# A change to a kernel

A Trainium2 kernel in raw Bass. Each change is traced through the code before it is run; then its result is given, and at the end why.

## The inputs

From the reference program:

~~~python
kernel_name = 'mk_adj_preln_d2_adj_r2_984c3d'
~~~

The reference program's inputs, by name, type and shape:

~~~text
x: float32 [32, 256, 128]
adj: float32 [256, 256]
L0_gnn_W1: float32 [256, 128]
L0_gnn_b1: float32 [256]
L0_gnn_g1: float32 [256]
L0_gnn_be1: float32 [256]
L0_gnn_W2: float32 [128, 256]
L0_gnn_b2: float32 [128]
L0_gnn_g2: float32 [128]
L0_gnn_be2: float32 [128]
L1_gnn_Wg0: float32 [128, 128]
L1_gnn_bg0: float32 [128]
L1_gnn_Wg1: float32 [128, 128]
L1_gnn_bg1: float32 [128]
L1_gnn_Wih: float32 [4, 512, 128]
L1_gnn_Whh: float32 [4, 512, 128]
L1_gnn_bih: float32 [4, 512]
L1_gnn_bhh: float32 [4, 512]
~~~

## The kernel

This version passes the check below. Parts that the changes do not touch are left out, as marked.

~~~python
import concourse.bass as bass
from concourse import mybir
from contextlib import ExitStack
F32 = mybir.dt.float32
F32R = mybir.dt.float32r
ALU = mybir.AluOpType
ACT = mybir.ActivationFunctionType
AX = mybir.AxisListType
P = 128
KIB = 1024
def gnn_lstm_kernel(nc, x, adj, W1, b1, g1, be1, W2, b2, g2, be2,
                    Wg0, bg0, Wg1, bg1, Wih, Whh, bih, bhh, out):
    B, N, D = x.shape
    TT = N // P
    HH = W1.shape[0] // P
    GB = 4
    NG = B // GB
    GC = GB * N
    BANK = 512
    CHUNKS = NG // 2
    CB = 2 * GB
    SKIP = Wih.shape[0]
    GATES = Wih.shape[1] // P
    RG = TT * GB
    EPS = 1e-5
    R_B1, R_G1, R_BE1 = 0, HH, 2 * HH
    R_B2, R_G2, R_BE2 = 3 * HH, 3 * HH + 1, 3 * HH + 2
    R_BIH = 3 * HH + 3
    R_BHH = R_BIH + SKIP * GATES
    R_BG = R_BHH + SKIP * GATES
    ROWS = R_BG + 2
    ctx = ExitStack()
    with ctx:
# ... lines 34 to 41 left out
        NMAT = 2 * SKIP - 1
# ... lines 43 to 46 left out
        z1 = at("z1", [P, HH, NG, GC], F32, AT_Z)
        h_hi = at("h_hi", [P, CHUNKS, CB * N], F32R, AT_Z)
        h_lo = at("h_lo", [P, CHUNKS, CB * N], F32R, AT_Z + 32 * KIB)
        z2 = at("z2", [P, NG, GC], F32, AT_Z2)
        agg_hi = at("agg_hi", [P, 2, GC], F32R, AT_Z2)
        agg_lo = at("agg_lo", [P, 2, GC], F32R, AT_Z2 + 8 * KIB)
# ... lines 53 to 55 left out
        raw_2 = at("raw_2", [P, HH * P], F32, AT_Z2 + 28 * KIB)
        raw_g = at("raw_g", [P, 2, D], F32, AT_Z2 + 29 * KIB)
        raw_v = at("raw_v", [ROWS, D], F32, AT_Z2 + 31 * KIB)
        normed2 = at("normed2", [P, 2, TT, GB, D], F32, AT_Z2)
        w1_hi = at("w1_hi", [P, HH, P], F32R, AT_Z2 + 22 * KIB)
        w1_lo = at("w1_lo", [P, HH, P], F32R, AT_Z2 + 23 * KIB)
        adj_t = at("adj_t", [P, TT, N], F32, AT_Z2 + 24 * KIB)
        mid_hi = at("mid_hi", [P, CHUNKS, BANK], F32R, AT_Z2)
        mid_lo = at("mid_lo", [P, CHUNKS, BANK], F32R, AT_Z2 + 8 * KIB)
        cell = at("cell", [P, CHUNKS, BANK], F32, AT_Z2 + 16 * KIB)
# ... lines 66 to 68 left out
        wl_hi = at("wl_hi", [P, NMAT, GATES, P], F32R, AT_WL)
        wl_lo = at("wl_lo", [P, NMAT, GATES, P], F32R, AT_WL + NMAT * 2 * KIB)
        normed = at("normed", [P, 2, TT, GB, D], F32, AT_Y)
        y_col = at("y_col", [P, 2, GC], F32, AT_Y)
        s_hi = at("s_hi", [P, 2, GC], F32R, AT_S)
        s_lo = at("s_lo", [P, 2, GC], F32R, AT_S + 8 * KIB)
        r_hi = at("r_hi", [P, 2, GC], F32R, AT_R)
        r_lo = at("r_lo", [P, 2, GC], F32R, AT_R + 8 * KIB)
        gate = at("gate", [P, SLOTS, GATES, BANK], F32, AT_Y)
        st1 = at("st1", [P, HH, 2 * NG, 6], F32, AT_R + 15 * KIB)
        st2 = at("st2", [P, 2 * NG, 6], F32, AT_Y)
        w2_t = at("w2_t", [P, HH, P], F32, AT_R + 14 * KIB)
        raw_a = at("raw_a", [P, TT, N], F32, AT_Z + 48 * KIB)
        a_norm = at("a_norm", [P, TT, N], F32, AT_Z + 50 * KIB)
        raw_1 = at("raw_1", [P, HH, D], F32, AT_Z + 52 * KIB)
        ahat_t = at("ahat_t", [P, TT, N], F32, AT_Z + 54 * KIB)
        lnst1 = at("lnst1", [P, CHUNKS, 2 * RG, 6], F32, AT_Z + 60 * KIB)
        lnt1 = at("lnt1", [P, CHUNKS, 6, 2 * RG], F32, AT_Z + 62 * KIB)
        w1_t = at("w1_t", [P, HH, P], F32, AT_Z + 56 * KIB)
        s_t = at("s_t", [P, 2, GC], F32, AT_S)
        agg_t = at("agg_t", [P, 2, GC], F32, AT_Z2)
        raw_l = at("raw_l", [P, NMAT, GATES, D], F32, AT_R)
# ... lines 91 to 95 left out
        ident = sb("ident", [P, P])
# ... lines 97 to 102 left out
        vec = sb("vec", [P, ROWS])
        lbias = sb("lbias", [P, SKIP * GATES])
        mv = sb("mv", [P, 3, 2])
        sc_a = sb("sc_a", [P, 3])
        sh_a = sb("sh_a", [P, 3])
        deg = sb("deg", [P, 5, TT])
        bnt = sb("bnt", [P, 4, HH])
# ... lines 110 to 113 left out
        rstd1 = sb("rstd1", [P, CHUNKS, 2 * RG])
        shift1 = sb("shift1", [P, CHUNKS, 2 * RG])
        rstd = sb("rstd", [P, 2, RG])
        shift = sb("shift", [P, 2, RG])
        ps = ctx.enter_context(nc.psum_tensor("ps", [P, 8, BANK], F32))
        def both(first):
            return ps[:, first:first + 2, :].rearrange("p a c -> p (a c)")
        def sem(name):
            return ctx.enter_context(nc.semaphore(name))
        ld_adj, ld_w1, ld_w, ld_vec, ld_lstm = (sem(n) for n in ("ld_adj", "ld_w1", "ld_w", "ld_vec", "ld_lstm"))
        EARLY = 3
        LOADS = [(0, GB // 2), (GB // 2, GB // 2), (GB, GB)] + [(c * CB, CB) for c in range(1, CHUNKS)]
        ld_x = [sem(f"ld_x{n}") for n in range(len(LOADS))]
        BATCHES = [(g * GB, GB) for g in range(EARLY, 4)] + [(c * CB, CB) for c in range(2, CHUNKS)]
        FIRST_STATS = 2 * EARLY + len(BATCHES)
        FIRST_TILES = NG + EARLY
        FIRST_TAILS = NG - EARLY
        const_ready = sem("const_ready")
        adj_ps, adj_sb = sem("adj_ps"), sem("adj_sb")
        sums_ps = sem("sums_ps")
# ... lines 134 to 139 stand in the diff
        rs_ps = sem("rs_ps")
        rs_read = sem("rs_read")
        whole_bank = sem("whole_bank")
        seeded_1, seeded_2 = sem("seeded_1"), sem("seeded_2")
        ident_ready = sem("ident_ready")
        wl_ps, wl_head, wl_done = sem("wl_ps"), sem("wl_head"), sem("wl_done")
        step = sem("step")
        pstep = sem("pstep")
        var_ready, root_ready = sem("var_ready"), sem("root_ready")
        st_ready, stat_ready = sem("st_ready"), sem("stat_ready")
# ... lines 150 to 155 stand in the diff
        y_ready, y_ps, x1_ready = sem("y_ready"), sem("y_ps"), sem("x1_ready")
        n_ready, n_head, n_tail = sem("n_ready"), sem("n_head"), sem("n_tail")
        agg2_ps, agg2_head, agg2_tail = (sem(n) for n in ("agg2_ps", "agg2_head", "agg2_tail"))
        r_ps, r_head, r_tail = sem("r_ps"), sem("r_head"), sem("r_tail")
        u_ps, u_head, u_tail = sem("u_ps"), sem("u_head"), sem("u_tail")
        h_ps, h_head, h_tail = sem("h_ps"), sem("h_head"), sem("h_tail")
        gates_ps = sem("gates_ps")
        gates_sb = sem("gates_sb")
        c_ready, tc_ready, h_done = sem("c_ready"), sem("tc_ready"), sem("h_done")
        even_ready, odd_ready = sem("even_ready"), sem("odd_ready")
        out_ps, row_ready = sem("out_ps"), sem("row_ready")
        out_done = sem("out_done")
        ACT_TILES = RG // 4
        HB = GB // 2
        def half_rows(v, h):
            return v.rearrange("p (t b) -> p t b", b=GB)[:, :, h * HB:(h + 1) * HB]
        def half_tiles(v, h):
            return v[:, :, h * HB:(h + 1) * HB, :]
        def batch_rows(first, graphs):
            return slice(first % CB // GB * RG, (first % CB + graphs) // GB * RG)
        def half_of_group(v, h):
            return half_tiles(v.rearrange("p (t b d) -> p t b d", t=TT, b=GB), h)
        STEPS = []
        for w in range(1, SKIP + 1):
            windows = N // w
            parts = -(-windows * CB // BANK)
            for part in range(parts):
                first, end = (-(-windows * k // parts) for k in (part, part + 1))
                for s in range(w):
                    STEPS.append((w, s, first, end - first))
# ... lines 186 to 209 left out
        final_unit = (CHUNKS - 1, LAST)
        UNIT, PIECE, ROW_BANK = {}, {}, {}
# ... lines 212 to 232 left out
        def gate_half_at(f, half):
            return GATE_AT[UNIT[final_unit], f] + half * GATES
        def columns(half):
            return slice(half * (BANK // 2), (half + 1) * (BANK // 2))
# ... lines 237 to 240 left out
        def cell_of(c, n):
            w, s, first, count = STEPS[n]
            if w == 1:
                return gate[:, UNIT[c, n] % SLOTS, 0, 0:count * CB]
            return cell[:, c, 0:count * CB]
        def of_group(t, i, k):
            return t[:, i, :].rearrange("p (t b) -> p t b", b=CB)[:, :, k * GB:(k + 1) * GB]
        def by_node(bank):
            return both(bank).rearrange("p (b t) -> p t b", b=GB)
        def seq(t, c, w, s, first, count):
            v = t[:, c, :].rearrange("p (t b) -> p t b", b=CB)
            lo = first * w + s
            return v[:, lo:lo + (count - 1) * w + 1:w, :]
# ... lines 254 to 256 left out
        def _(sp):
            def load_x(n):
                first, graphs = LOADS[n]
                sp.dma_start(x_row[:, first:first + graphs, :, :],
                             x[first:first + graphs, :, :].rearrange("b (p t) d -> p b t d", t=TT)).then_inc(ld_x[n], 16)
# ... lines 262 to 270 left out
            for w in range(SKIP):
                sp.dma_start(raw_l[:, w, :, :], Wih[w].rearrange("(q p) d -> p q d", p=P)).then_inc(ld_lstm, 16)
            for w in range(1, SKIP):
                sp.dma_start(raw_l[:, SKIP + w - 1, :, :], Whh[w].rearrange("(q p) d -> p q d", p=P)).then_inc(ld_lstm, 16)
            for row, v in ((R_B1, b1), (R_G1, g1), (R_BE1, be1)):
                sp.dma_start(raw_v[row:row + HH, :], v.rearrange("(k p) -> k p", p=P)).then_inc(ld_vec, 16)
            for row, v in ((R_B2, b2), (R_G2, g2), (R_BE2, be2)):
                sp.dma_start(raw_v[row:row + 1, :], v.rearrange("(k p) -> k p", p=P)).then_inc(ld_vec, 16)
            for row, v in ((R_BG, bg0), (R_BG + 1, bg1)):
                sp.dma_start(raw_v[row:row + 1, :], v.rearrange("(k p) -> k p", p=P)).then_inc(ld_vec, 16)
            for row, v in ((R_BIH, bih), (R_BHH, bhh)):
                sp.dma_start(raw_v[row:row + SKIP * GATES, :], v.rearrange("w (q p) -> (w q) p", p=P)).then_inc(ld_vec, 16)
# ... lines 283 to 289 left out
        def _(pool):
            pool.memset(ident[:, :], 0.0).then_inc(const_ready, 1)
# ... lines 292 to 297 left out
            links = {"value": 0}
            def link(instruction):
                links["value"] = links["value"] + 1
                instruction.then_inc(pstep, 1)
                pool.wait_ge(pstep, links["value"])
# ... lines 303 to 305 left out
            def layernorm_stats(n, stats, temps, rstd_, shift_):
# ... lines 307 to 315 left out
                link(pool.tensor_scalar(v4, both_, 4.0 / D, 4.0 * EPS, ALU.mult, ALU.add))
                link(pool.tensor_tensor(v4, v4, sq, ALU.add))
                link(pool.tensor_tensor(half_r, v4, powers[:, 0:v4.shape[-1]], ALU.pow))
# ... lines 319 to 333 left out
            for g in range(EARLY):
                c, k = divmod(g, 2)
                rows = slice(k * RG, (k + 1) * RG)
                for h in range(2):
# ... lines 338 to 341 left out
                    link(pool.tensor_tensor(root_, v, minus_half, ALU.pow))
# ... lines 343 to 351 left out
            for n, (first, graphs) in enumerate(BATCHES):
                c, rows = first // CB, batch_rows(first, graphs)
                half_r, v4, less_mean2 = (lnt1[:, c, t, rows] for t in (2, 4, 5))
                pool.wait_ge(st_ready, 2 * EARLY + n + 1)
                link(pool.tensor_tensor(half_r, v4, powers[:, 0:v4.shape[-1]], ALU.pow))
                pool.tensor_tensor(shift1[:, c, rows], less_mean2, half_r, ALU.mult)
                pool.tensor_scalar(rstd1[:, c, rows], half_r, 2.0, None, ALU.mult).then_inc(stat_ready, 1)
                pool.wait_ge(stat_ready, 2 * EARLY + n + 1)
                for g in range(first // GB, (first + graphs) // GB):
                    rows = slice(g % 2 * RG, (g % 2 + 1) * RG)
                    normalise(normed, EARLY + g, g, rstd1[:, c, rows], shift1[:, c, rows], max(0, g - 2 - EARLY + 1))
            root(1, bnt[:, 1, 0:HH], bnt[:, 0, 0:HH])
            root(2, bnt[:, 1, 0:1], bnt[:, 0, 0:1])
            for h in range(2):
# ... lines 366 to 368 left out
                link(pool.tensor_tensor(root_, v, minus_half, ALU.pow))
# ... lines 370 to 376 left out
            for g in range(1, NG):
# ... lines 378 to 381 left out
        def _(pe):
# ... lines 383 to 386 left out
            def aggregate(k, a_hi, a_lo, done, graphs=range(GB)):
                for b in graphs:
                    for m in range(TT):
                        rows = slice((m * GB + b) * D, (m * GB + b + 1) * D)
# ... lines 391 to 393 left out
            def early_aggregate(g):
                k = g % 2
                for h in range(2):
# ... lines 397 to 399 left out
                    for b in range(h * HB, (h + 1) * HB):
                        for m in range(TT):
                            rows = slice((m * GB + b) * D, (m * GB + b + 1) * D)
# ... lines 403 to 405 left out
            def early_product(g):
                for c in range(2):
                    cols = slice(c * BANK, (c + 1) * BANK)
                    pe.wait_ge(early_sb, 2 * g + c + 1)
                    for hh in range(HH):
                        if g:
                            pe.wait_ge(z1_sb, 2 * (g - 1) + hh + 1)
                        last = pe.matmul(ps[:, 4 + 2 * hh + c, :], w1_t[:, hh, :], agg_t[:, g % 2, cols],
                                         start=True, stop=True)
                        if c:
                            last.then_inc(z1_ps, 1)
            def weights_1(g, hh, c):
                cols = slice(c * BANK, (c + 1) * BANK)
                return three(ps[:, 4 + 2 * hh + c, :], w1_hi[:, hh, :], w1_lo[:, hh, :],
                             agg_hi[:, g % 2, cols], agg_lo[:, g % 2, cols], True, True)
            def aggregate_1(g):
                pe.wait_ge(n_tail, g - EARLY + 1)
                if g - 2 < EARLY:
                    pe.wait_ge(early_sb, 2 * (g - 2) + 2)
                else:
                    pe.wait_ge(agg_tail, g - 2 - EARLY + 1)
                aggregate(g % 2, ahat_hi, ahat_lo, agg_ps)
            def first_product(g):
                pe.wait_ge(agg_tail, g - EARLY + 1)
                for hh in range(HH):
                    pe.wait_ge(z1_sb, 2 * (g - 1) + hh + 1)
# ... lines 432 to 437 stand in the diff
                for n in range(TT):
                    last = pe.matmul(ps[:, 7, t:t + 1], raw_a[:, n, t:N:TT], ones[:, 0:1], start=n == 0, stop=n == TT - 1)
            last.then_inc(sums_ps, 1)
            for m in range(TT):
                for n in range(TT):
                    last = pe.transpose(ps[:, 0, m * N + n * P:m * N + (n + 1) * P],
                                        raw_a[:, n, m:N:TT], ident[:, :])
            last.then_inc(adj_ps, 1)
            pe.wait_ge(scaled, 1)
            for m in range(TT):
                for n in range(TT):
                    last = pe.transpose(ps[:, 4 + m, n * P:(n + 1) * P],
                                        a_norm[:, n, m:N:TT], ident[:, :])
                last.then_inc(ahat_ps, 1)
            pe.wait_ge(ld_w1, 16)
            for k in range(HH):
                last = pe.transpose(ps[:, 6, k * P:(k + 1) * P], raw_1[:, k, :], ident[:, :])
            last.then_inc(w1_ps, 1)
            pe.wait_ge(ahat_whole, TT)
            pe.wait_ge(adj_sb, 1)
            early_aggregate(0)
            pe.wait_ge(w1_whole, 1)
            for g in range(1, EARLY):
                early_product(g - 1)
                early_aggregate(g)
            pe.wait_ge(ahat_ready, 1)
            pe.wait_ge(w1_ready, 1)
            aggregate_1(EARLY)
            early_product(EARLY - 1)
# ... lines 467 to 476 stand in the diff
            last.then_inc(w2_ps, 1)
# ... lines 478 to 507 stand in the diff
                                     start=hh == 0, stop=hh == HH - 1, skip_group_check=True)
                last.then_inc(z2_ps, 1)
            pe.wait_ge(wl_done, 4)
            transpose_lstm(4, NMAT - 4)
            def rows_again(k, bank):
                for t in range(TT):
                    for b in range(GB):
                        last = pe.transpose(ps[:, bank + t, b * D:(b + 1) * D],
                                            y_col[:, k, b * N + t:(b + 1) * N:TT], ident[:, :])
                last.then_inc(y_ps, 1)
            for h in range(2):
                pe.wait_ge(y_ready, h + 1)
                for t in range(TT):
                    for b in range(HB):
                        first = (h * HB + b) * N + t
                        last = pe.transpose(ps[:, 4 + h, (t * HB + b) * D:(t * HB + b + 1) * D],
                                            y_col[:, 0, first:first + N - t:TT], ident[:, :])
                last.then_inc(y_ps, 1)
            pe.wait_ge(y_ready, 3)
            pe.wait_ge(z2_sb, 2 + NG)
# ... lines 528 to 531 left out
            pe.wait_ge(wl_done, NMAT)
# ... lines 533 to 547 left out
            def first_weights(i, k):
                pe.wait_ge(seeded_1, 2 * i + k + 1)
                for c in range(2):
                    pe.wait_ge(agg2_tail, 2 * (2 * i + k) + c + 1)
                    dst = ps[:, 4 + 2 * k + c, :]
                    cols = slice(c * BANK, (c + 1) * BANK)
                    three(dst, wg_hi[:, 0, :], wg_lo[:, 0, :], s_hi[:, k, cols], s_lo[:, k, cols],
                          False, True).then_inc(r_ps, 1)
            def second_weights(i, k, rows_too):
                if rows_too:
                    pe.wait_ge(x1_ready, 2 * i + 5 + k + 1)
                for n in range(GB * TT):
                    if n % 4 == 0:
                        pe.wait_ge(r_tail, 2 * (2 * i + k) + n // 4 + 1)
                    cols = slice(n // TT * N + n % TT, (n // TT + 1) * N, TT)
                    dst = ps[:, 2 * k + n // 4, (n % 4) * P:(n % 4 + 1) * P]
                    pe.matmul(dst, r_hi[:, k, cols], wg_hi[:, 1, :], start=True, stop=False, skip_group_check=True)
                    pe.matmul(dst, r_hi[:, k, cols], wg_lo[:, 1, :], start=False, stop=False, skip_group_check=True)
                    last = pe.matmul(dst, r_lo[:, k, cols], wg_hi[:, 1, :], start=False, stop=True, skip_group_check=True)
                    if n % 4 == 3:
                        last.then_inc(u_ps, 1)
            def second_aggregate(i, k):
                pe.wait_ge(seeded_2, 2 * i + k + 1)
                for b in range(GB):
                    if b % 2 == 0:
                        pe.wait_ge(u_tail, 2 * (2 * i + k) + b // 2 + 1)
                    for m in range(TT):
                        cols = slice(b * N + m * P, b * N + (m + 1) * P)
                        last = three(ps[:, 4 + 2 * k + b // 2, (b % 2) * N:(b % 2 + 1) * N],
                                     s_hi[:, k, cols], s_lo[:, k, cols],
# ... lines 578 to 613 left out
            for i in range(1, CHUNKS):
                graph_layers(i, i < CHUNKS - 2, i == 1)
            def last_unit():
                c, n = final_unit
                w, s, first, count = STEPS[n]
                x_hi, x_lo = (seq(t, c, w, s, first, count) for t in (h_hi, h_lo))
                for half in range(2):
                    graphs = slice(half * GB, (half + 1) * GB)
                    for f in (0, 2, 3, 1):
                        bank_free(half_bank(f, half))
                        three(ps[:, half_bank(f, half), 0:BANK // 2], wl_hi[:, w - 1, f, :], wl_lo[:, w - 1, f, :],
# ... lines 625 to 633 left out
            def unit(c, n, within):
                w, s, first, count = STEPS[n]
                u = UNIT[c, n]
                cols = count * CB
                x_hi, x_lo = (seq(t, c, w, s, first, count) for t in (h_hi, h_lo))
                if w == 1:
                    pe.wait_ge(h_tail, 2 + (2 * c + 2 if u < 2 else NG))
                    if u == 1:
                        pe.wait_ge(h_tail, 2 + NG - 1)
# ... lines 643 to 692 left out
        def _(act):
            def normalise(dst, n, i, k, rstd_, shift_, tiles):
                for m in range(RG - tiles, RG):
                    t, b = divmod(m, GB)
                    last = act.activation(dst[:, k, t, b, :], x_row[:, i * CB + (k * GB + b), t, :], ACT.Identity,
                                          bias=shift_[:, m:m + 1], scale=rstd_[:, m:m + 1])
# ... lines 699 to 704 left out
            def rows_head(src, n, k):
                act.wait_ge(n_ready, n + 1)
                act.activation(s_hi[:, k, :], src[:, k, :, :, :].rearrange("p t b d -> p (t b d)"),
                               ACT.Relu).then_inc(n_head, 1)
            def early_rows(g, h):
# ... lines 710 to 714 left out
                for b in range(h * HB, (h + 1) * HB):
                    m = k * RG + GB + b
                    last = act.activation(normed[:, k, 1, b, :], x_row[:, g * GB + b, 1, :], ACT.Identity,
                                          bias=shift1[:, c, m:m + 1], scale=rstd1[:, c, m:m + 1])
                last.then_inc(n_act, 1)
            def early_rows_out(g, h):
# ... lines 721 to 725 left out
                act.activation(half_of_group(s_t[:, k, :], h), half_tiles(normed[:, k, :, :, :], h),
                               ACT.Relu).then_inc(n_head, 1)
            def early_aggregate_out(g, h):
                cols = slice(h * BANK, (h + 1) * BANK)
                act.wait_ge(early_ps, 2 * g + h + 1)
                act.activation(agg_t[:, g % 2, cols], ps[:, 2 * (g % 2) + h, :], ACT.Copy).then_inc(early_sb, 1)
            def aggregate_head(g):
                act.wait_ge(agg_ps, g - EARLY + 1)
                act.activation(agg_hi[:, g % 2, :], both(2 * (g % 2)), ACT.Copy).then_inc(agg_head, 1)
            def hidden(g):
                for hh in range(HH):
                    act.wait_ge(z1_ps, 2 * g + hh + 1)
                    act.activation(z1[:, hh, g, :], both(4 + 2 * hh), ACT.Copy).then_inc(z1_sb, 1)
            def next_rows_1(g):
                c, k = divmod(g, 2)
                batch = [n for n, (first, graphs) in enumerate(BATCHES) if first <= g * GB < first + graphs][0]
                act.wait_ge(stat_ready, 2 * EARLY + batch + 1)
                if g - 2 < EARLY:
                    act.wait_ge(n_head, 2 * (g - 2) + 2)
                else:
                    act.wait_ge(n_tail, g - 2 - EARLY + 1)
                rows = slice(k * RG, (k + 1) * RG)
                normalise(normed, EARLY + g, c, k, rstd1[:, c, rows], shift1[:, c, rows], ACT_TILES)
                if g - 2 < EARLY:
                    act.wait_ge(early_ps, 2 * (g - 2) + 2)
                else:
                    act.wait_ge(agg_ps, g - 2 - EARLY + 1)
                rows_head(normed, EARLY + g, k)
            act.wait_ge(adj_ps, 1)
            for m in range(TT):
                last = act.activation(adj_t[:, m, :].rearrange("p (j s) -> p s j", s=TT),
                                      ps[:, 0, m * N:(m + 1) * N].rearrange("p (s j) -> p s j", s=TT), ACT.Copy)
# ... lines 758 to 760 left out
            act.activation(ahat_t[:, 0, :].rearrange("p (j s) -> p s j", s=TT),
                           ps[:, 4, 0:N].rearrange("p (s j) -> p s j", s=TT), ACT.Identity,
                           scale=dinv[:, 0:1]).then_inc(ahat_whole, 1)
# ... lines 764 to 767 left out
            act.activation(w1_t[:, :, :].rearrange("p k c -> p (k c)"), ps[:, 6, 0:HH * P], ACT.Copy).then_inc(w1_whole, 1)
# ... lines 769 to 775 left out
            act.activation(w1_hi[:, :, :], w1_t[:, :, :], ACT.Copy).then_inc(w1_head, 1)
            act.wait_ge(ahat_whole, TT)
            act.activation(ahat_hi[:, :, :], ahat_t[:, :, :], ACT.Copy).then_inc(ahat_head, 1)
            for g in range(2, EARLY):
                hidden(g - 2)
                for h in range(2):
                    early_rows(g, h)
                    early_aggregate_out(g - 1, h)
                    early_rows_out(g, h)
            hidden(EARLY - 2)
            next_rows_1(EARLY)
            for h in range(2):
                early_aggregate_out(EARLY - 1, h)
            next_rows_1(EARLY + 1)
            for g in range(EARLY, NG):
                aggregate_head(g)
                if g == EARLY:
                    hidden(g - 1)
                if g + 2 < NG:
# ... lines 795 to 811 stand in the diff
            act.activation(z2[:, NG - 1, :], both(6), ACT.Copy).then_inc(z2_sb, 1)
            act.wait_ge(bn2_ready, 1)
            def batchnormed(i, k):
                if i:
                    act.wait_ge(y_ps, 2 * i + k)
                if 2 * i + k == NG - 1:
                    act.wait_ge(z2_sb, 2 + NG)
                act.activation(y_col[:, k, :], z2[:, 2 * i + k, :], ACT.Identity,
                               bias=sh_a[:, 2:3], scale=sc_a[:, 2:3]).then_inc(y_ready, 1)
            def tanh_c(c, n):
                w, s, first, count = STEPS[n]
                u, cols = UNIT[c, n], count * CB
                act.wait_ge(c_ready, u + 1)
                act.activation(gate[:, u % SLOTS, 2, 0:cols], cell_of(c, n), ACT.Tanh).then_inc(tc_ready, 1)
            def last_gates_in(before):
                c, n = final_unit
                u, w = UNIT[c, n], STEPS[n][0]
                act.wait_ge(h_done, u - SLOTS + 1)
                g_ = gate[:, u % SLOTS, :, :]
                def taken(f, half):
                    act.wait_ge(gates_ps, gate_half_at(f, half))
                    col = (w - 1) * GATES + f
                    act.activation(g_[:, f, columns(half)], ps[:, half_bank(f, half), 0:BANK // 2],
                                   ACT.Tanh if f == 2 else ACT.Sigmoid,
                                   bias=lbias[:, col:col + 1]).then_inc(gates_sb, 1)
# ... lines 837 to 851 left out
            def gates_in(c, n, before):
                w, s, first, count = STEPS[n]
                cols, u = count * CB, UNIT[c, n]
                if u >= SLOTS:
                    act.wait_ge(h_done, u - SLOTS + 1)
                for f in gates_of(n):
                    act.wait_ge(gates_ps, GATE_AT[u, f])
                    col = (w - 1) * GATES + f
                    act.activation(gate[:, u % SLOTS, f, 0:cols], ps[:, bank_of(u, f), 0:cols],
                                   ACT.Tanh if f == 2 else ACT.Sigmoid,
                                   bias=lbias[:, col:col + 1]).then_inc(gates_sb, 1)
                    if f == 2 and before:
                        tanh_c(*before)
            def aggregated_head(i, k):
                act.wait_ge(agg2_ps, 2 * i + k + 2)
                for c in range(2):
                    act.activation(s_hi[:, k, c * BANK:(c + 1) * BANK], ps[:, 2 * k + c, :], ACT.Copy).then_inc(agg2_head, 1)
            def first_weights_head(i, k):
                for c in range(2):
                    act.wait_ge(r_ps, 2 * (2 * i + k) + c + 1)
                    act.activation(r_hi[:, k, c * BANK:(c + 1) * BANK], ps[:, 4 + 2 * k + c, :], ACT.Relu).then_inc(r_head, 1)
            def seed(layer, k, done):
                act.activation(both(4 + 2 * k).rearrange("p (b t) -> p b t", b=GB),
                               bias_rows[:, layer, :].unsqueeze(1).broadcast_to((P, GB, N)), ACT.Copy).then_inc(done, 1)
# ... lines 876 to 884 left out
            def second_weights_head(i, k):
                for c in range(2):
                    act.wait_ge(u_ps, 2 * (2 * i + k) + c + 1)
                    act.activation(s_hi[:, k, c * BANK:(c + 1) * BANK], ps[:, 2 * k + c, :], ACT.Copy).then_inc(u_head, 1)
            def layers_head(i, k):
                act.wait_ge(h_ps, 2 * i + k + 1)
                act.activation(of_group(h_hi, i, k), by_node(4 + 2 * k), ACT.Relu).then_inc(h_head, 1)
# ... lines 892 to 916 left out
            for h in range(2):
                cols = slice(h * BANK, (h + 1) * BANK)
                act.activation(y_col[:, 0, cols], z2[:, 0, cols], ACT.Identity,
                               bias=sh_a[:, 2:3], scale=sc_a[:, 2:3]).then_inc(y_ready, 1)
            batchnormed(0, 1)
            for n in range(5, NMAT):
                lstm_head(n, ps[:, n % 4, :])
            for k in range(2):
                batchnormed(1, k)
            for h in range(2):
                act.wait_ge(stat_ready, FIRST_STATS + h + 1)
                for b in range(h * HB, (h + 1) * HB):
                    m = GB + b
                    last = act.activation(normed2[:, 0, 1, b, :], x_row[:, b, 1, :], ACT.Identity,
                                          bias=shift[:, 0, m:m + 1], scale=rstd[:, 0, m:m + 1])
# ... lines 932 to 934 left out
                act.activation(s_hi[:, 0, :].rearrange("p (t b d) -> p t b d", t=TT, b=GB)[:, :, h * HB:(h + 1) * HB, :],
                               half_tiles(normed2[:, 0, :, :, :], h), ACT.Relu).then_inc(n_head, 1)
# ... lines 937 to 959 left out
            for i in range(1, CHUNKS):
                graph_layers(i, i + 1 < CHUNKS, i + 3 < CHUNKS, i == 1)
# ... lines 962 to 972 left out
        def _(dve):
            for s in (z2_sb, h_tail):
                dve.sem_inc(s, 2)
            links = {"value": 0}
            def link(instruction):
                links["value"] = links["value"] + 1
                instruction.then_inc(step, 1)
                dve.wait_ge(step, links["value"])
            def split(head, tail, src):
                link(dve.tensor_copy(head, src))
                return dve.tensor_tensor(tail, src, head.bitcast(F32), ALU.subtract)
            def rows_tail(src, n, k):
                dve.wait_ge(n_head, n + 1)
                dve.scalar_tensor_tensor(out=s_lo[:, k, :], in0=src[:, k, :, :, :].rearrange("p t b d -> p (t b d)"),
                                         scalar=0.0, in1=s_hi[:, k, :].bitcast(F32), op0=ALU.max,
                                         op1=ALU.subtract).then_inc(n_tail, 1)
            def row_stats(i, k):
                for t in range(TT):
                    for b in range(GB):
                        last = dve.bn_stats(lnst[:, k, t * GB + b, :], x_row[:, i * CB + (k * GB + b), t, :])
# ... lines 993 to 1007 stand in the diff
                dve.wait_ge(root_ready, n + 1)
                link(dve.tensor_tensor(scale, root, gamma, ALU.mult))
                if width == 1:
                    dve.scalar_tensor_tensor(out=shift_, in0=d, scalar=scale, in1=beta, op0=ALU.mult,
                                             op1=ALU.add).then_inc(done, 1)
                else:
                    link(dve.tensor_tensor(d, d, scale, ALU.mult))
                    dve.tensor_tensor(shift_, d, beta, ALU.add).then_inc(done, 1)
            def row_tiles(g, graphs):
                ready = [n for n, (first, count) in enumerate(LOADS) if first <= g * GB + graphs[0] < first + count][0]
                dve.wait_ge(ld_x[ready], 16)
                c, k = divmod(g, 2)
                for b in graphs:
                    for t in range(TT):
                        last = dve.bn_stats(lnst1[:, c, k * RG + t * GB + b, :], x_row[:, g * GB + b, t, :])
                return last
            def early_stats(g, h):
                link(row_tiles(g, range(h * HB, (h + 1) * HB)))
            def early_affine(g, h):
                c, k = divmod(g, 2)
                rows = slice(k * RG, (k + 1) * RG)
                for t in range(TT):
                    for b in range(h * HB, (h + 1) * HB):
                        last = dve.bn_aggr(first_mv[:, t * GB + b, :], lnst1[:, c, k * RG + t * GB + b, :])
                link(last)
# ... lines 1033 to 1041 left out
            def batch_stats(n):
                first, graphs = BATCHES[n]
                for g in range(first // GB, (first + graphs) // GB):
                    last = row_tiles(g, range(GB))
                link(last)
                c, rows = first // CB, batch_rows(first, graphs)
# ... lines 1048 to 1052 left out
                link(dve.tensor_tensor(both_, stats[:, :, 2], stats[:, :, 5], ALU.add))
                dve.tensor_tensor(sq, diff, diff, ALU.mult)
                dve.tensor_scalar(less_mean2, mean2, -1.0, None, ALU.mult)
                link(dve.tensor_scalar(v4, both_, 4.0 / D, 4.0 * EPS, ALU.mult, ALU.add))
                dve.tensor_tensor(v4, v4, sq, ALU.add).then_inc(st_ready, 1)
            def aggregate_tail(g):
                dve.wait_ge(agg_head, g - EARLY + 1)
                dve.tensor_tensor(agg_lo[:, g % 2, :], both(2 * (g % 2)), agg_hi[:, g % 2, :].bitcast(F32),
                                  ALU.subtract).then_inc(agg_tail, 1)
            def hidden_stats(g):
                for hh in range(HH):
                    dve.wait_ge(z1_sb, 2 * g + hh + 1)
                    for c in range(2):
                        dve.bn_stats(st1[:, hh, 2 * g + c, :],
                                     z1[:, hh, g, c * BANK:(c + 1) * BANK]).then_inc(step, 1)
                        links["value"] = links["value"] + 1
# ... lines 1069 to 1072 left out
            for t in range(TT):
                last = dve.tensor_tensor(ahat_t[:, t, 0:P], raw_a[:, t, t:N:TT], ident[:, :], ALU.mult)
            link(last)
            link(dve.reduce_sum(diag, ahat_t[:, :, 0:P], axis=AX.X))
            link(dve.scalar_tensor_tensor(out=rest, in0=row, scalar=1.0, in1=diag, op0=ALU.add, op1=ALU.subtract))
# ... lines 1078 to 1082 left out
            for t in range(TT):
                block_ = raw_a[:, t, t:N:TT]
                last = dve.tensor_tensor(block_, block_, ident[:, :], ALU.add)
            link(last)
# ... lines 1087 to 1092 left out
            dve.tensor_scalar(ahat_t[:, 1, :].rearrange("p (j s) -> p s j", s=TT),
                              ps[:, 5, 0:N].rearrange("p (s j) -> p s j", s=TT), dinv[:, 1:2], None,
                              ALU.mult).then_inc(ahat_whole, 1)
            early_affine(0, 1)
            for g, h in [(g, h) for g in range(1, EARLY) for h in range(2)]:
                early_stats(g, h)
                early_affine(g, h)
            batch_stats(0)
            w1_parts()
            hidden_stats(0)
            batch_stats(1)
            hidden_stats(1)
            rows_tail(normed, EARLY + EARLY, EARLY % 2)
            batch_stats(2)
            rows_tail(normed, EARLY + EARLY + 1, (EARLY + 1) % 2)
            for g in range(EARLY, NG):
                aggregate_tail(g)
# ... lines 1110 to 1118 stand in the diff
            for layer in range(2):
                last = dve.tensor_scalar(bias_rows[:, layer, :], ps[:, 7, 0:N], vec[:, R_BG + layer:R_BG + layer + 1], None,
                                         ALU.mult)
            last.then_inc(rs_read, 1)
            dve.tensor_tensor(lbias[:, :], vec[:, R_BIH:R_BIH + SKIP * GATES], vec[:, R_BHH:R_BHH + SKIP * GATES], ALU.add)
            dve.tensor_copy(ident_r[:, :], ident[:, :])
            split(adj_hi[:, :, :], adj_lo[:, :, :], adj_t[:, :, :])
            dve.wait_ge(ld_w, 48)
            split(wg_hi[:, :, :], wg_lo[:, :, :], raw_g[:, :, :])
            def lstm_tail(n, bank):
                dve.wait_ge(wl_head, n + 1)
                dve.tensor_tensor(wl_lo[:, n, :, :].rearrange("p q c -> p (q c)"), bank,
                                  wl_hi[:, n, :, :].rearrange("p q c -> p (q c)").bitcast(F32),
                                  ALU.subtract).then_inc(wl_done, 1)
            def second_out(i, k):
                dve.wait_ge(z2_ps, 2 * i + k + 1)
                dve.tensor_copy(z2[:, 2 * i + k, :], both(4 + 2 * k)).then_inc(z2_sb, 1)
                dve.wait_ge(z2_sb, 2 + 2 * i + k + 1)
                for c in range(2):
                    dve.bn_stats(st2[:, 2 * (2 * i + k) + c, :],
                                 z2[:, 2 * i + k, c * BANK:(c + 1) * BANK]).then_inc(step, 1)
            with dve.Fori(0, CHUNKS - 1) as i:
# ... lines 1141 to 1143 left out
            second_out(CHUNKS - 1, 0)
            lstm_tail(CHUNKS - 1, ps[:, CHUNKS - 1, :])
            for c in range(2):
                dve.wait_ge(z2_ps, NG + c)
                dve.bn_stats(st2[:, 2 * NG - 2 + c, :], ps[:, 6 + c, :]).then_inc(last_stats, 1)
            links["value"] = links["value"] + NG * 2 - 2
            dve.wait_ge(step, links["value"])
            dve.wait_ge(last_stats, 2)
            batchnorm_affine(2, [st2[:, :, :]], HH, 1, (R_B2, R_G2, R_BE2), bn2_ready)
# ... lines 1153 to 1158 left out
            def first_half_group(h):
                dve.wait_ge(y_ps, h + 1)
                rows = x_row[:, h * HB:(h + 1) * HB, :, :].rearrange("p b t d -> p t b d")
                link(dve.tensor_tensor(rows, ps[:, 4 + h, :].rearrange("p (t b d) -> p t b d", t=TT, b=HB), rows, ALU.add))
                tiles = [t * GB + b for t in range(TT) for b in range(h * HB, (h + 1) * HB)]
                for m in tiles:
                    last = dve.bn_stats(lnst[:, 0, m, :], x_row[:, m % GB, m // GB, :])
                last.then_inc(x1_ready, 1)
                dve.wait_ge(x1_ready, h + 1)
                for m in tiles:
                    last = dve.bn_aggr(first_mv[:, m, :], lnst[:, 0, m, :])
                link(last)
# ... lines 1171 to 1183 left out
            def aggregated_tail(i, k):
                for c in range(2):
                    cols = slice(c * BANK, (c + 1) * BANK)
                    dve.wait_ge(agg2_head, 2 * (2 * i + k) + c + 1)
                    dve.tensor_tensor(s_lo[:, k, cols], ps[:, 2 * k + c, :], s_hi[:, k, cols].bitcast(F32),
                                      ALU.subtract).then_inc(agg2_tail, 1)
            def first_weights_tail(i, k):
                for c in range(2):
                    cols = slice(c * BANK, (c + 1) * BANK)
                    dve.wait_ge(r_head, 2 * (2 * i + k) + c + 1)
                    dve.scalar_tensor_tensor(out=r_lo[:, k, cols], in0=ps[:, 4 + 2 * k + c, :], scalar=0.0,
                                             in1=r_hi[:, k, cols].bitcast(F32), op0=ALU.max,
                                             op1=ALU.subtract).then_inc(r_tail, 1)
            def second_weights_tail(i, k):
                for c in range(2):
                    cols = slice(c * BANK, (c + 1) * BANK)
                    dve.wait_ge(u_head, 2 * (2 * i + k) + c + 1)
                    dve.tensor_tensor(s_lo[:, k, cols], ps[:, 2 * k + c, :], s_hi[:, k, cols].bitcast(F32),
# ... lines 1202 to 1232 left out
            for n in range(5, NMAT):
# ... lines 1234 to 1259 left out
            def count(instruction):
                links["value"] = links["value"] + 1
                instruction.then_inc(step, 1)
                return links["value"]
            def result(c, n):
                w, s, first, count = STEPS[n]
# ... lines 1266 to 1276 left out
            def h_parts(c, n):
                w, s, first, windows = STEPS[n]
# ... lines 1279 to 1282 left out
            def head_of(c, n, h_there):
                hi, lo, h_ = h_parts(c, n)
                dve.wait_ge(step, h_there)
                return count(dve.tensor_copy(hi, h_))
            def tail_of(c, n, head_there):
                hi, lo, h_ = h_parts(c, n)
                dve.wait_ge(step, head_there)
# ... lines 1290 to 1312 left out
            def last_unit(before):
# ... lines 1314 to 1318 left out
                def new_cell(half, kept):
                    dve.wait_ge(step, kept)
# ... lines 1321 to 1348 left out
            for kind, *which in ORDER:
# ... lines 1350 to 1356 left out
                w, s, first, windows = STEPS[n]
                cols, u = windows * CB, UNIT[c, n]
# ... lines 1359 to 1380 left out
                if s:
                    dve.wait_ge(step, kept_there)
# ... lines 1383 to 1405 left out
~~~

## The check

Each version is built for the chip and then run in the instruction-level simulator with its race detector on. The run must end, and the outputs must be finite and agree with the reference within bounds. A version can fail by a data race, a semaphore race, a deadlock, NaN or inf, wrong values, a read of memory that it has not written, or a refusal by the build. The simulator fills memory that was never written with NaN and refuses most reads of bytes that still belong to an earlier tile.

## Change 1, to the kernel above

~~~diff
--- before.py
+++ after.py
@@ -134,6 +134,7 @@
         scaled, ahat_ps = sem("scaled"), sem("ahat_ps")
         ahat_head, ahat_ready = sem("ahat_head"), sem("ahat_ready")
         w1_ps, w1_head, w1_ready = sem("w1_ps"), sem("w1_head"), sem("w1_ready")
+        vec_read = sem("vec_read")
         vec_ps, w2_ps, w2_sb = sem("vec_ps"), sem("w2_ps"), sem("w2_sb")
         early_ps, early_sb = sem("early_ps"), sem("early_sb")
         w1_whole, ahat_whole = sem("w1_whole"), sem("ahat_whole")
@@ -150,6 +151,7 @@
         n_act = sem("n_act")
         agg_ps, agg_head, agg_tail = (sem(n) for n in ("agg_ps", "agg_head", "agg_tail"))
         z1_ps, z1_sb = sem("z1_ps"), sem("z1_sb")
+        last_ps, last_read = sem("last_ps"), sem("last_read")
         bn1_ready, bn2_ready = sem("bn1_ready"), sem("bn2_ready")
         hid_ready, z2_ps, z2_sb = sem("hid_ready"), sem("z2_ps"), sem("z2_sb")
         last_stats = sem("last_stats")
@@ -432,6 +434,11 @@
                     for c in range(2):
                         last = weights_1(g, hh, c)
                     last.then_inc(z1_ps, 1)
+            def transpose_lstm(first, count):
+                for n in range(first, first + count):
+                    for q in range(GATES):
+                        last = pe.transpose(ps[:, n % 4, q * P:(q + 1) * P], raw_l[:, n, q, :], ident[:, :])
+                    last.then_inc(wl_ps, 1)
             pe.wait_ge(const_ready, 3)
             pe.wait_ge(ld_adj, 16)
             for t in range(TT):
@@ -467,10 +474,17 @@
             for g in range(EARLY, NG - 1):
                 aggregate_1(g + 1)
                 first_product(g)
-            first_product(NG - 1)
             pe.wait_ge(ld_vec, 16 * 10)
+            pe.transpose(ps[:, 1, 0:ROWS], raw_v[:, :], ident[0:ROWS, 0:ROWS]).then_inc(vec_ps, 1)
+            pe.wait_ge(agg_tail, NG - EARLY)
+            for hh in range(HH):
+                pe.wait_ge(z1_sb, 2 * (NG - 2) + hh + 1)
+                for c in range(2):
+                    weights_1(NG - 1, hh, c).then_inc(last_ps, 1)
+            pe.wait_ge(ld_lstm, 16 * NMAT)
+            pe.wait_ge(vec_read, 1)
+            transpose_lstm(0, 4)
             pe.wait_ge(z1_sb, 2 * NG)
-            pe.transpose(ps[:, 5, 0:ROWS], raw_v[:, :], ident[0:ROWS, 0:ROWS]).then_inc(vec_ps, 1)
             pe.wait_ge(ld_w, 48)
             for k in range(HH):
                 last = pe.transpose(ps[:, 6, k * P:(k + 1) * P], raw_2[:, k * P:(k + 1) * P], ident[:, :])
@@ -478,30 +492,28 @@
             for m in range(TT):
                 last = pe.matmul(ps[:, 7, 0:N], ones[:, :], adj_t[:, m, :], start=m == 0, stop=m == TT - 1)
             last.then_inc(rs_ps, 1)
-            def transpose_lstm(first, count):
-                for n in range(first, first + count):
-                    for q in range(GATES):
-                        last = pe.transpose(ps[:, n % 4, q * P:(q + 1) * P], raw_l[:, n, q, :], ident[:, :])
-                    last.then_inc(wl_ps, 1)
-            pe.wait_ge(ld_lstm, 16 * NMAT)
-            transpose_lstm(0, 4)
             pe.wait_ge(w2_sb, 1)
             pe.wait_ge(rs_read, 1)
-            def second_product(i, k):
+            def second_product(i, k, halves):
                 pe.wait_ge(z2_sb, 2 * i + k + 1)
                 for hh in range(HH):
-                    pe.wait_ge(hid_ready, HH * (2 * i + k) + hh + 1)
+                    if not (halves and hh == 0):
+                        pe.wait_ge(hid_ready, 1 + HH * (2 * i + k) + hh + 1)
                     for c in range(2):
+                        if halves and hh == 0:
+                            pe.wait_ge(hid_ready, c + 1)
                         last = pe.matmul(ps[:, 4 + 2 * k + c, :], w2_t[:, hh, :],
                                          z1[:, hh, 2 * i + k, c * BANK:(c + 1) * BANK],
                                          start=hh == 0, stop=hh == HH - 1, skip_group_check=True)
                 last.then_inc(z2_ps, 1)
-            with pe.Fori(0, CHUNKS - 1) as i:
+            second_product(0, 0, True)
+            second_product(0, 1, False)
+            with pe.Fori(1, CHUNKS - 1) as i:
                 for k in range(2):
-                    second_product(i, k)
-            second_product(CHUNKS - 1, 0)
+                    second_product(i, k, False)
+            second_product(CHUNKS - 1, 0, False)
             pe.wait_ge(z2_sb, NG)
-            pe.wait_ge(hid_ready, HH * NG)
+            pe.wait_ge(hid_ready, 1 + HH * NG)
             for c in range(2):
                 for hh in range(HH):
                     last = pe.matmul(ps[:, 6 + c, :], w2_t[:, hh, :], z1[:, hh, NG - 1, c * BANK:(c + 1) * BANK],
@@ -795,17 +807,26 @@
                     next_rows_1(g + 2)
                 if g > EARLY:
                     hidden(g - 1)
-            hidden(NG - 1)
+            for hh in range(HH):
+                act.wait_ge(last_read, 2 * hh + 2)
+                act.activation(z1[:, hh, NG - 1, :], both(4 + 2 * hh), ACT.Copy).then_inc(z1_sb, 1)
             def lstm_head(n, bank):
                 act.wait_ge(wl_ps, n + 1)
                 act.activation(wl_hi[:, n, :, :].rearrange("p q c -> p (q c)"), bank, ACT.Copy).then_inc(wl_head, 1)
             act.wait_ge(bn1_ready, 1)
-            with act.Fori(0, CHUNKS) as i:
+            def hidden_relu(g, hh, cols):
+                v = z1[:, hh, g, cols]
+                act.activation(v, v, ACT.Relu, bias=sh_a[:, hh:hh + 1], scale=sc_a[:, hh:hh + 1]).then_inc(hid_ready, 1)
+            for c in range(2):
+                hidden_relu(0, 0, slice(c * BANK, (c + 1) * BANK))
+            hidden_relu(0, 1, slice(0, GC))
+            for hh in range(HH):
+                hidden_relu(1, hh, slice(0, GC))
+            lstm_head(0, ps[:, 0, :])
+            with act.Fori(1, CHUNKS) as i:
                 for k in range(2):
                     for hh in range(HH):
-                        v = z1[:, hh, 2 * i + k, :]
-                        act.activation(v, v, ACT.Relu, bias=sh_a[:, hh:hh + 1],
-                                       scale=sc_a[:, hh:hh + 1]).then_inc(hid_ready, 1)
+                        hidden_relu(2 * i + k, hh, slice(0, GC))
                 lstm_head(i, ps[:, i, :])
             lstm_head(4, ps[:, 0, :])
             act.wait_ge(last_stats, 2)
@@ -993,15 +1014,11 @@
                 last.then_inc(st_ready, 1)
             def batchnorm_affine(n, stats, first, width, rows, done):
                 for k, s in enumerate(stats):
-                    last = dve.bn_aggr(mv[:, first + k, :], s)
-                link(last)
+                    link(dve.bn_aggr(mv[:, first + k, :], s))
                 mean, var = mv[:, first:first + width, 0], mv[:, first:first + width, 1]
                 v, root, mu, d = (bnt[:, t, 0:width] for t in range(4))
                 scale, shift_ = sc_a[:, first:first + width], sh_a[:, first:first + width]
                 dve.tensor_scalar(v, var, EPS, None, ALU.add).then_inc(var_ready, 1)
-                if n == 1:
-                    dve.wait_ge(vec_ps, 1)
-                    link(dve.tensor_copy(vec[:, :], ps[:, 5, 0:ROWS]))
                 bias, gamma, beta = (vec[:, r:r + width] for r in rows)
                 link(dve.tensor_tensor(mu, mean, bias, ALU.add))
                 link(dve.tensor_tensor(d, bias, mu, ALU.subtract))
@@ -1110,9 +1127,18 @@
                 if g + 2 < NG:
                     rows_tail(normed, EARLY + g + 2, g % 2)
                 hidden_stats(g - 1)
-            hidden_stats(NG - 1)
-            dve.wait_ge(step, links["value"])
-            batchnorm_affine(1, [st1[:, hh, :, :] for hh in range(HH)], 0, HH, (R_B1, R_G1, R_BE1), bn1_ready)
+            dve.wait_ge(vec_ps, 1)
+            dve.tensor_copy(vec[:, :], ps[:, 1, 0:ROWS]).then_inc(vec_read, 1)
+            dve.wait_ge(vec_read, 1)
+            for hh in range(HH):
+                for c in range(2):
+                    dve.wait_ge(last_ps, 2 * hh + c + 1)
+                    last = dve.bn_stats(st1[:, hh, 2 * NG - 2 + c, :], ps[:, 4 + 2 * hh + c, :]).then_inc(last_read, 1)
+                dve.wait_ge(step, links["value"])
+                dve.wait_ge(last_read, 2 * hh + 2)
+                last = dve.bn_aggr(mv[:, hh, :], st1[:, hh, :, :])
+            link(last)
+            batchnorm_affine(1, [], 0, HH, (R_B1, R_G1, R_BE1), bn1_ready)
             dve.wait_ge(w2_ps, 1)
             dve.tensor_copy(w2_t[:, :, :], ps[:, 6, 0:HH * P].rearrange("p (k c) -> p k c", k=HH)).then_inc(w2_sb, 1)
             dve.wait_ge(rs_ps, 1)
~~~

### Trace

**Step 1. Hunks in diff order.**
- Semaphores `vec_read`, `last_ps`, `last_read` are added.
- PE: `transpose_lstm` is defined earlier. It writes banks `n % 4` and increments `wl_ps`.
- PE: `first_product(NG - 1)` becomes an inline product that increments `last_ps` once per bank. The vector transpose moves from bank 5 to bank 1, before that product. `transpose_lstm(0, 4)` moves ahead of the W2 transposes.
- PE: `second_product` gains `halves`; groups 0 and 1 are peeled; the `hid_ready` targets after the two halves gain 1; the Fori starts at 1.
- ACT: `hidden(NG - 1)` waits on `last_read`. The relu of group 0, hh 0 is split in two; chunk 0 is peeled.
- DVE `batchnorm_affine`: each `bn_aggr` is linked, and the bank 5 copy goes.
- DVE tail: `vec` is copied from bank 1, the last stats are read from banks 4 to 7, and the aggregations are inline.

**Step 2. Sizes.** `lstm_head(i, ps[:, i, :])` over `CHUNKS`, followed by n = 4, gives CHUNKS = 4 and NG = 8. The peeled code uses hh 0 and 1, so HH = 2. The two tiles and GC = 1024 fit `both`. `raw_l` at AT_R before `w2_t` at +14 KiB fits NMAT = 7, so SKIP = 4. GATES is 4, so ROWS = 9 + 16 + 16 + 2 = 43.

**Step 3. Is bank 1 free for the vector transpose?** Aggregates of even g use banks 0 and 1, and the last is g = 6. Its readers are `aggregate_head(6)` and `aggregate_tail(6)`. The PE has just run `first_product(6)`, which waits `agg_tail` >= 4. That count comes from the DVE tail of g = 6, itself behind `agg_head` >= 4. Aggregate 7 writes banks 2 and 3. Bank 1 has no reader left. The source needs `ld_vec` 160, and the printed DMAs number 3 + 3 + 2 + 2 = 10. `raw_v` lies at AT_Z2 + 31 KiB, above `agg_lo` (ends at 16 KiB) and `adj_t` (ends at 26 KiB).

**Step 4. `vec`.** The DVE waits `vec_ps` >= 1, copies, increments `vec_read` and waits on it itself. Every later read of `vec` (bias, gamma, beta, `lbias`, `bias_rows`) comes after that. The only other printed fill was the removed bank 5 copy, so no reader depends on it any more. 43 columns match `[P, ROWS]`.

**Step 5. LSTM transposes into banks 0 to 3, earlier.** Bank 1 is protected by `pe.wait_ge(vec_read, 1)`. Bank 0 was released with g = 6. Banks 2 and 3 hold aggregate 7, whose readers finish at `agg_tail` = 5, and `pe.wait_ge(agg_tail, NG - EARLY)` is exactly 5. `raw_l` is complete at 16 * NMAT. The SP lines that might gate these loads are partly left out, so nothing is claimed about them; the printed loads put `raw_l` before `raw_v` with no wait between. Consumers still wait `wl_ps` >= n + 1, and n >= 4 still waits `wl_done` >= 4.

**Step 6. The last product.** hh 0 waits `z1_sb` >= 13 and hh 1 waits >= 14, as `first_product(7)` did. Increments of `last_ps` run 1 to 4 for banks 4, 5, 6, 7. DVE waits are 2 * hh + c + 1 = 1, 2, 3, 4. The Trainium skill's PSUM page makes any two engines in one bank and quadrant an error, reads against reads included. Could ACT copy banks 4 and 5 while DVE reads them? ACT waits `last_read` >= 2, reached after both `bn_stats`; for banks 6 and 7 it waits >= 4. Meanwhile DVE is in 6 and 7, and the PE in 6, 7 or 0 to 3. The chain `last_ps` to DVE to `last_read` also orders ACT behind the matmuls.

**Step 7. Reuse of banks 4 to 7 by the PE.** W2 transposes and row sums come after `z1_sb` >= 16. ACT increments 15 and 16 after reading, and ACT started after DVE. `second_product(0, 0, True)` then writes 4 and 5, clear of ACT and DVE. Group 1 writes 6 and 7 after `w2_sb` and `rs_read`.

**Step 8. Stats and aggregation.** `hidden_stats(0..6)` fill slots 0 to 13; the new code writes 14 and 15 for each hh. Before each `bn_aggr`, `step` >= `links["value"]` covers slots 0 to 13 and `last_read` >= 2, then 4, covers the rest. Is `mv[:, 0, :]` visible to `mean`? The hh 0 `bn_aggr` has no increment of its own. The hh 1 one is linked, and the DVE queue is strict FIFO per the Trainium skill's PSUM page, but issue order alone is not visibility. Here the wait is on a later DVE instruction's completion, which in a strict FIFO queue covers the earlier `bn_aggr`. The former code also linked just the last of the pair. No stale read follows.

**Step 9. `batchnorm_affine`.** With `[]` the loop does nothing, and `mv` is ready from the inline code. For n = 2 one aggregation is linked, as before. Removing the copy takes away its `vec_ps` wait, replaced earlier, and a link after `v`. `v` goes to Pool through `var_ready` on its own instruction; `mu` and `d` use other slots of `bnt`. Nothing printed in DVE reads `v`.

**Step 10. `hid_ready` by hand.** ACT: halves of group 0 hh 0 give 1 and 2; hh 1 gives 3; group 1 gives 4 and 5; group 2 (Fori i = 1) gives 6 and 7; group 7 ends at 17. PE: group 0 waits 1, 2, then 1 + 0 + 1 + 1 = 3. Group 1: 4, 5. Group 2: 1 + 4 + 0 + 1 = 6. The last wait is 1 + 16 = 17. Half c = 0 covers columns 0 to 511, just what matmul c = 0 reads. Trips: PE Fori i = 1, 2, then groups 6 and 7; ACT Fori i = 1, 2, 3. A constant on the left of an index expression already occurs in `2 + 2 * i + k + 1`.

**Step 11. `z2_sb` and `wl`.** `z2_sb` starts at 2; groups 0 and 1 wait 1 and 2, group 2 waits 3. `lstm_head(0)` is peeled once, and i = 1..3 follow, so `wl_head` still reaches 4 before n = 4.

**Step 12. Is there a cycle?** PE blocks on `vec_read`; DVE reaches the copy after `hidden_stats(6)`, which needs `z1_sb` 14, from ACT `hidden(6)`, from `z1_ps` 14, issued by PE earlier. DVE's `last_ps` waits are met before PE's `vec_read` wait. ACT's `last_read` follows from DVE alone. `z1_ps` now stops at 14, and no printed wait asks for more.

**Step 13. Overlays.** `z1[:, 1, 7]` covers `lnst1` and `lnt1` at AT_Z + 60 KiB; its write now comes later than before, behind DVE's stats. `st1` is 2 * 16 * 24 = 768 B at AT_R + 15 KiB, clear of `raw_l` (14 KiB).

**Step 14. Weighing.** No fault was found. The riskiest new access is the early transposition into banks 0 to 3 beside the `vec` copy, closed by `pe.wait_ge(vec_read, 1)` and the `agg_tail` wait of 5. Next is ACT and DVE sharing banks 4 to 7, closed by `act.wait_ge(last_read, 2 * hh + 2)`. What remains is the unprinted SP gating. The version is expected to pass.

Verdict before the run: it passes the check (chance of passing: 88 in 100).

### Result

The version failed with a data race.

~~~text
RaceCondition: Single-core race (core 0)
READ(z1_50) without proper synchronization with prior op WRITE(z1_50) which is Activation instruction #65, but this READ is only synchronized with Activation instructions through #64.
Prior Instruction I-3525 : ACT Activation wait:S[last_read]>=2 out=[dt.float32@z1_50_set+7168:[[16384, 128], [1, 1024]]] in=[dt.float32@ps_set+2048:[[4096, 128], [1, 1024]], 0, 1, 0] func=ActivationFunctionType.Copy  update:S[z1_sb]++1
Current Instruction I-3565 : ACT Activation out=[dt.float32@z1_50_set:R[Activation_tmp_3563][[16384, 128], [1, 1024]]] in=[dt.float32@z1_50_set:R[Activation_tmp_3563][[16384, 128], [1, 1024]], dt.float32@sh_a_106_set:[[3, 128], [1, 1]], dt.float32@sc_a_105_set:[[3, 128], [1, 1]], 0] func=ActivationFunctionType.Relu  update:S[hid_ready]++1
~~~

## Trying a fix

The message pairs ACT's copy into `z1` at +7168 (hh 0, group 7, `last_read` >= 2, Activation #65) with a relu in `act.Fori(1, CHUNKS)` that is ordered only through #64. At i = 3, k = 1 that relu reads group 7. Formerly `hidden_stats(NG - 1)` waited for `z1_sb` 15 and 16 before `bn1_ready`, so ACT's `bn1_ready` wait covered its own copies. The change takes those stats from PSUM after `last_ps`. DVE now waits only up to `z1_sb` 14, so `bn1_ready` covers groups 0 to 6 alone, and queue order does not make a write visible. ACT must wait for `z1_sb` >= 2 * NG, which covers the hh 1 copy too. Placed just before the Fori, it leaves DVE's PSUM statistics and the peeled relus of groups 0 and 1 as they are.

~~~diff
--- before.py
+++ after.py
@@ -824,4 +824,5 @@
                 hidden_relu(1, hh, slice(0, GC))
             lstm_head(0, ps[:, 0, :])
+            act.wait_ge(z1_sb, 2 * NG)
             with act.Fori(1, CHUNKS) as i:
                 for k in range(2):
~~~

The sixteen `z1_sb` increments all sit on ACT copies issued before this wait, and the last two need only DVE's `last_read`, so the wait cannot deadlock and no count moves. It orders both group 7 copies before the loop's relus. Groups 0 and 1 stay covered by `bn1_ready`. The PE's last products follow the relus through `hid_ready`. The remaining risk is a later fault in left-out lines that this race stopped the run from reaching. Chance of passing: 90 in 100.

The patched version passed the check.

The run confirms that waiting for all sixteen `z1_sb` increments orders both group 7 copies before the relus; the patched version was not run on a chip. The patch cures the fault by a real wait and keeps every part of the change. It gives up a little freedom: the relus of groups 2 to 6 also stand behind the wait, though only group 7 needs it. The wait could also stand elsewhere before the relus of group 7, for example directly after `act.wait_ge(bn1_ready, 1)`.

## Why change 1 failed

The rule that decides the case is the check's own: a read needs a wait or an explicit drain that covers the earlier write, even when both run on one engine. Before the change ACT met it through DVE: `hidden_stats(NG - 1)` waited on ACT's copies, and `bn1_ready` carried that back in `act.wait_ge(bn1_ready, 1)`.

The chip is not settled. The Trainium skill's VectorE page measures stale same-engine reads, including a ScalarE accumulator output used as the next `scale`, but one intervening op removed them on VectorE. Here several relus intervene, so harm is unlikely; not run.

The trace in hindsight. The forecast was wrong. Step 10 counted `hid_ready` for groups 0 to 7 and checked the PE as reader, but never asked what lets the relu itself read `z1[:, hh, 7, :]`. Step 6 followed ACT's `last_read` waits only for the PSUM banks. Step 12 noted that `z1_ps` stops at 14 and did not put the matching question to `z1_sb`: which wait before the relu still needs 15 and 16? Step 14 is therefore false where it finds no fault and leaves only the unprinted SP gating open.

The removed call `hidden_stats(NG - 1)` raised that question in the diff. The PE's `pe.wait_ge(z1_sb, 2 * NG)` still stands but does not hold ACT, so the absence was visible in the printed code.

Step 8 raised the same-engine question for `mv`. Its close stands: the wait is on a later DVE instruction's completion, and the former code, which passed the check, also linked only the last of the pair. The patched version keeps those lines, and the check accepts them.

To carry over. When a change removes a consumer's waits on a write, for example by moving its reads from SBUF to PSUM, list those waits. Check whether any later access, on the writing engine too, relied on them through the consumer's answer.
